# A change to a kernel

A Trainium2 kernel in raw Bass. Each change is traced through the code before it is run; then its result is given, and at the end why.

## The inputs

From the reference program:

~~~python
kernel_name = 'mk_conv_preact_d4_conv_nchw16_r4_758e38'
~~~

The reference program's inputs, by name, type and shape:

~~~text
x: float32 [8, 16, 128, 128]
L0_conv_weights: float32 [16, 16, 3, 3]
L0_conv_biases: float32 [16]
L2_conv_weight: float32 [16, 16, 3, 3]
L3_conv_K: float32 [3, 3, 16, 16]
~~~

## The kernel

This version passes the check below. Parts that the changes do not touch are left out, as marked.

~~~python
import concourse.bass as bass
import numpy as np
from concourse import mybir
from contextlib import ExitStack
B, C, H, W = 8, 16, 128, 128
G = 8
GC = C // G
EPS = 1e-5
TAPS = 3
WIN = 8
OUT_ROWS = WIN - TAPS + 1
NBLK = -(-H // OUT_ROWS)
LAST_ROW = H + 1 - WIN
OP = OUT_ROWS * C
FULL = (NBLK - 1) * OUT_ROWS
SPLIT_G = [(0, 4), (4, 4), (8, 4), (12, 4), (16, 4), (20, 2)]
NG = len(SPLIT_G)
WN = TAPS * OP
NMAT = 4
ROUNDS = C // (2 * NMAT)
NCHK = C // NMAT
STEPS = 5
K_IDENT = 0
K_SEL = K_IDENT + 128
K_RES = K_SEL + 128
K_TAP = K_RES + WN
K_HOT = K_TAP + TAPS * OUT_ROWS
K_EDGE = K_HOT + G
K_SHARE = K_EDGE + 4
K_ALL = K_SHARE + 4
# ... lines 31 to 35 left out
    row, ch = q // C, q % C
# ... lines 37 to 51 left out
    for dy in range(TAPS):
# ... lines 53 to 61 left out
def at(per, b, n=0):
    return b * per + n
def wait(eng, sem, value):
    if isinstance(value, int) and value <= 0:
        return
    eng.wait_ge(sem, value)
def build(nc, x, w0, b0, w2, w3, consts, y, rows_dram):
    f32, f32r = mybir.dt.float32, mybir.dt.float32r
    ALU, ACT, AX = mybir.AluOpType, mybir.ActivationFunctionType, mybir.AxisListType
    ctx = ExitStack()
    with ctx:
        def sb(name, shape, dt=f32):
            return ctx.enter_context(nc.sbuf_tensor(name, shape, dt))
        def pb(name, shape):
            return ctx.enter_context(nc.psum_tensor(name, shape, f32))
        def sem(name):
            return ctx.enter_context(nc.semaphore(name))
# ... lines 79 to 132 left out
        cA, cC = Conv("A", w0), Conv("C", w2)
        cD = Conv("D", w3, cA.d)
# ... lines 135 to 137 left out
        x1 = sb("x1", [H, C, W])
        x2 = sb("x2", [H, C, W])
        DN = sb("DN", [H, C, W])
        st = sb("st", [128, G, 6])
        dev = sb("dev", [128, 2, G * 2])
        tB = sb("tB", [128, 6, G])
        tC = sb("tC", [128, 6, G])
        pick = sb("pick", [128, 2, G])
        R = [[sb(f"R{s}{j}", [128, NMAT, 128]) for j in range(2)] for s in range(2)]
        V = [sb(f"V{ch}", [128, NMAT, 128]) for ch in range(NCHK)]
        U = [sb(f"U{ch}", [128, NMAT, 128]) for ch in range(NCHK)]
        sums = sb("sums", [128, 2, C])
# ... lines 150 to 154 left out
        R_ps = [pb(f"R_ps{s}", [128, NMAT, 128]) for s in range(2)]
        V_ps = [pb(f"V_ps{s}", [128, NMAT, 128]) for s in range(2)]
        win_ps = pb("win_ps", [128, 512])
        row_ps = pb("row_ps", [128, 512])
        s_xsp = sem("x_loaded_by_sp")
        s_xsp1, s_xpool1 = sem("x_1_loaded_by_sp"), sem("x_1_loaded_by_pool")
        s_x1 = sem("x1_rows_loaded")
        s_x1_pool = sem("x1_rows_0_1_loaded_by_pool")
        sB_bn, sB_sum, sB_ve, sB_sd = (sem(f"rows_B_{n}") for n in ("stat", "sum", "var", "sqrt"))
        sC_bn, sC_sum, sC_ve, sC_sd = (sem(f"rows_C_{n}") for n in ("stat", "sum", "var", "sqrt"))
        s_chainB = sem("chain_B")
# ... lines 166 to 169 left out
        s_V0 = sem("V0_ready")
# ... lines 171 to 176 left out
        s_R0 = sem("R0_ready")
        s_Rp = sem("R_product")
        s_Vp = sem("V_product")
        s_R = sem("R_ready")
        s_V = sem("V_ready")
        s_U = sem("U_ready")
        s_keep = sem("x1_kept")
        s_xs = sem("x2_stored")
        s_x2 = sem("x2_ready")
        s_ycol = sem("y_column_ready")
# ... lines 187 to 192 left out
        SP_X, POOL_X = (0, 1, 2, 5), (3, 4)
        SP_ROWS, POOL_ROWS = (0, 2, 3, 5), (1, 4)
        SP_Y, POOL_Y = (0, 2, 4, 5), (1, 3)
# ... lines 196 to 198 left out
        n_x1, n_x1_pool = NBLK, windows_of(POOL_ROWS)
# ... lines 200 to 202 left out
        n_y = NBLK
        def x1_moved(b):
            return at(16 * n_x1, b, -16 * n_x1_pool * (1 if isinstance(b, int) and b == 1 else 2))
        def load_x(eng, b, g):
# ... lines 207 to 220 left out
        def rows_from_windows(eng, b, g, done=s_x1, first=0):
# ... lines 222 to 270 left out
        TAIL = [(k0, k1, min(k1 // SPLIT_G[0][1] + 1, NG)) for k0, k1 in ((0, 9), (9, 18), (18, NBLK))]
# ... lines 272 to 317 left out
        def col(c, j, n=1, rows=128):
            return c.col[0:rows, j:j + n]
        NWIN_1, NWIN_2, NWIN_3 = 3, 8, 5
        NWIN = NWIN_1 + NWIN_2 + NWIN_3 + 2
# ... lines 322 to 328 left out
        def win_stats_1(dve, c, b, *parts):
            n, last = (n_x3 if c is cD else n_x), NBLK // 3
            tail = is_tail(c, b)
            rows, src = (OP, cC.out) if tail else (128, c.win)
            for part in parts:
                turn = b if c is cD or (isinstance(b, int) and b == 0) else b - 1
                if c is cA1 and part < 2:
                    dve.wait_ge(*((s_xsp1, 16 * n_xs_sp), (s_xpool1, 16 * n))[part])
                elif c is cA and part == 0:
                    dve.wait_ge(s_xsp, at(16 * n_xs_sp, turn, 16 * n_xs_sp))
                elif not tail and c is not cA1 and part == (1 if c is cA else 0):
                    dve.wait_ge(c.s_win, at(16 * n, turn, 16 * n))
                for j in (range(3), range(3, 6), range(6, last))[part]:
                    if tail:
                        dve.wait_ge(cC.s_out, at(NG, b, (3 * j + 2) // SPLIT_G[0][1] + 1))
                    dve.bn_stats(c.bn[0:rows, j, :], src[:, 3 * j:3 * j + 3, :])
                if part == 2:
                    link = Chain(dve, c.s_chain, NWIN, b)
                    link(dve.bn_stats(c.bn[0:rows, last, :], src[:, NBLK - 1, :]))
                    dve.memset(col(c, SPARE), 0.0)
                    dve.bn_aggr(c.mv[0:rows, 0, :], c.bn[0:rows, 0:last, :])
                    link(dve.bn_aggr(c.mv[0:rows, 1, :], c.bn[0:rows, last, :]))
                    shares(dve, link, c, b, c.mv[0:rows, 0, 0:1], c.mv[0:rows, 1, 0:1])
                    assert link.n == NWIN_1
        def win_stats_2(dve, c, b):
            link = Chain(dve, c.s_chain, NWIN, b, NWIN_1)
            rows = OP if is_tail(c, b) else 128
            dve.wait_ge(c.s_sum, at(2, b, 1))
            link(dve.tensor_copy(col(c, MEAN), win_ps[:, 0:1]))
            dev2 = col(c, DEV, 2, rows=rows)
            link(dve.tensor_scalar(dev2, c.mv[0:rows, :, 0], col(c, MEAN, rows=rows), None, ALU.subtract))
            link(dve.tensor_tensor(dev2, dev2, dev2, ALU.mult))
            link(dve.tensor_tensor(dev2, dev2, c.mv[0:rows, :, 1], ALU.add))
            shares(dve, link, c, b, col(c, DEV, rows=rows), col(c, DEV + 1, rows=rows))
            link(dve.tensor_scalar(col(c, ADD, 2), edge_drop, col(c, MEAN), None, ALU.mult))
            link(dve.tensor_scalar(col(c, NEG), col(c, MEAN), -1.0, None, ALU.mult))
            if is_tail(c, b):
                dve.wait_ge(s_tail[0], 16 * n_tail[0])
            first = dve.tensor_scalar(c.win[:, 0, :], c.win[:, 0, :], edge_keep[:, 0:1], col(c, ADD),
                                      ALU.mult, ALU.add)
            if is_tail(c, b):
                first.then_inc(s_first, 1)
            if c is not cD:
                link(dve.tensor_tensor(col(c, OUTB, rows=OP), col(c, MEAN, rows=OP), bias[:, :], ALU.add))
            else:
                link(dve.tensor_copy(col(c, OUTB), col(c, MEAN)))
            if is_tail(c, b):
                dve.wait_ge(s_first, 1)
                dve.memset(col(c, SPARE), 0.0).then_inc(c.s_fix, 1)
            else:
                last_window(dve, c).then_inc(c.s_fix, 1)
            assert link.n == NWIN_1 + NWIN_2
# ... lines 381 to 383 left out
        def win_stats_3(dve, c, b):
            link = Chain(dve, c.s_chain, NWIN, b, NWIN_1 + NWIN_2)
            dve.wait_ge(c.s_sum, at(2, b, 2))
            dve.tensor_scalar(col(c, VE), win_ps[:, 1:2], EPS, None, ALU.add).then_inc(c.s_ve, 1)
            dve.wait_ge(c.s_sd, at(1, b, 1))
            newton(dve, link, col(c, INV), col(c, VE), col(c, SD), col(c, T1), col(c, T2))
        def win_weights(dve, c, b):
            conv_weights(dve, Chain(dve, c.s_chain, NWIN, b, NWIN - 2), c, b, col(c, INV))
# ... lines 392 to 400 left out
        def low_parts(dve, c, b, g):
            k0, kn = SPLIT_G[g]
            dve.wait_ge(c.s_dh, at(NG, b, g + 1))
            dve.scalar_tensor_tensor(c.d[:, 1, k0:k0 + kn, 1:W + 1], c.win[:, k0:k0 + kn, :], col(c, MEAN),
                                     c.d[:, 0, k0:k0 + kn, 1:W + 1].bitcast(f32),
                                     ALU.subtract, ALU.subtract).then_inc(c.s_dl, 1)
        def high_parts(act, c, b, g):
            k0, kn = SPLIT_G[g]
            if c is cD:
                if isinstance(b, int) and b + 2 >= B:
                    act.wait_ge(cA.s_acc, at(NG, B))
                else:
                    act.wait_ge(cA.s_acc, at(NG, b + 2, g + 1))
            if is_tail(c, b) and g == 2:
                act.wait_ge(s_tail[1], 16 * n_tail[1])
            if is_tail(c, b) and g == 4:
                act.wait_ge(s_tail[2], 16 * n_tail[2])
            if is_tail(c, b) and g == 5:
                act.wait_ge(s_last, 1)
            if g == 0:
                act.wait_ge(c.s_fix, at(1, b, 1))
                if c is not cA1:
                    wait(act, c.s_acc, at(NG, b))
                if c is cC and isinstance(b, int) and b == 0:
                    act.wait_ge(cA.s_acc, 2 * NG)
                if c is cA:
                    wait(act, cD.s_acc, at(NG, b - 2))
                if c is cC:
                    act.wait_ge(c.s_win, at(16 * n_x2, b, 16 * n_x2))
            act.activation(c.d[:, 0, k0:k0 + kn, 1:W + 1], c.win[:, k0:k0 + kn, :], ACT.Identity,
                           bias=col(c, NEG)).then_inc(c.s_dh, 1)
        def win_mean(pe, c, b):
            rows = OP if is_tail(c, b) else 128
            pe.wait_ge(c.s_stat, at(2, b, 1))
            pe.matmul(win_ps[:, 0:1], same_group[0:rows, :], col(c, SUM, rows=rows), start=True, stop=True)\
                .then_inc(c.s_sum, 1)
        def win_var(pe, c, b):
            rows = OP if is_tail(c, b) else 128
            pe.wait_ge(c.s_stat, at(2, b, 2))
            pe.matmul(win_ps[:, 1:2], same_group[0:rows, :], col(c, SUM, rows=rows), start=True, stop=True)\
                .then_inc(c.s_sum, 1)
        NROW = 4 + 5
        def row_stats_1(dve, rows, s_bn, half):
            for g in range(half * G // 2, (half + 1) * G // 2):
                ins = dve.bn_stats(st[:, g, :], rows[:, GC * g:GC * (g + 1), :])
            if half == 1:
                ins.then_inc(s_bn, 1)
        def row_stats_2(dve, link, s_bn, s_sum, t, b):
            mean = t[:, 0, :]
            halves = st[:, :, :].rearrange("p g (a t) -> p (g a) t", t=3)
            dve.wait_ge(s_bn, at(2, b, 1))
            dve.wait_ge(s_sum, at(2, b, 1))
            link(dve.tensor_reduce(mean, row_ps[:, 0:2 * G].rearrange("p (g a) -> p g a", a=2), AX.X, ALU.add))
            d, sq = dev[:, 0, :], dev[:, 1, :]
            link(dve.tensor_tensor(d.rearrange("p (g a) -> p g a", a=2),
                                   halves[:, :, 1].rearrange("p (g a) -> p g a", a=2),
                                   mean.unsqueeze(2).broadcast_to([128, G, 2]), ALU.subtract))
            link(dve.scalar_tensor_tensor(sq, d, float(GC * W // 2), d, ALU.mult, ALU.mult))
            dve.tensor_tensor(sq, sq, halves[:, :, 2], ALU.add).then_inc(s_bn, 1)
        def row_stats_3(dve, link, s_sum, s_ve, t, b):
            dve.wait_ge(s_sum, at(2, b, 2))
            link(dve.tensor_reduce(t[:, 4, :], row_ps[:, 2 * G:4 * G].rearrange("p (g a) -> p g a", a=2),
                                   AX.X, ALU.add))
            dve.tensor_scalar(t[:, 2, :], t[:, 4, :], EPS, None, ALU.add).then_inc(s_ve, 1)
# ... lines 465 to 467 left out
        def row_mean(pe, s_bn, s_sum, b):
            pe.wait_ge(s_bn, at(2, b, 1))
            pe.matmul(row_ps[:, 0:2 * G], ones_mean[:, :],
                      st[:, :, :].rearrange("p g (a t) -> p (g a) t", t=3)[:, :, 1],
                      start=True, stop=True).then_inc(s_sum, 1)
        def row_var(pe, s_bn, s_sum, b):
            pe.wait_ge(s_bn, at(2, b, 2))
            pe.matmul(row_ps[:, 2 * G:4 * G], ones_var[:, :], dev[:, 1, :], start=True, stop=True)\
                .then_inc(s_sum, 1)
        def conv_group(pe, c, b, g, prev, beside=False):
            k0, kn = SPLIT_G[g]
            if g == 0:
                pe.wait_ge(c.s_w, at(1, b, 1))
            pe.wait_ge(c.s_dl, at(NG, b, g + 1))
            if c is cC:
                pe.wait_ge(s_pad, at(NG, b, g + 1))
            if beside and g < 2:
                pe.wait_ge(s_V0, at(NCHK, b + 1, 2 + g + 1))
            elif g >= 2:
                pe.wait_ge(c.s_out, at(NG, b, g - 1))
            elif prev is not None:
                pe.wait_ge(prev[0].s_out, at(NG, prev[1], NG - 1 + g))
            n = 0
            for dx in range(TAPS):
                for wp, dp in ((0, 0), (0, 1), (1, 0)):
                    ins = pe.matmul(conv_ps[g % 2][0:OP, 0:kn, :], c.w[:, wp, dx * OP:(dx + 1) * OP],
                                    c.d[:, dp, k0:k0 + kn, dx:dx + W], start=n == 0, stop=n == 8)
                    n += 1
            ins.then_inc(c.s_acc, 1)
        def conv_out(act, c, b, g):
            k0, kn = SPLIT_G[g]
            act.wait_ge(c.s_acc, at(NG, b, g + 1))
            if g == 0:
                if c is cA and not (isinstance(b, int) and b == 0):
                    act.wait_ge(s_x1, x1_moved(b))
                if c is cC and isinstance(b, int) and b == 0:
                    act.wait_ge(s_x1, x1_moved(2))
                    act.wait_ge(s_x1_pool, 2 * 16 * n_x1_pool)
                if c is cC:
                    wait(act, cD.s_win, at(16 * n_x3, b))
                    wait(act, s_ycol, at(1, b))
                    wait(act, s_yrow, at(16, b))
                if c is cD:
                    wait(act, s_y, at(16 * n_y, b))
            wn = W - 1 if c is cD else W
            act.activation(c.out[:, k0:k0 + kn, 0:wn], conv_ps[g % 2][0:OP, 0:kn, 0:wn], ACT.Identity,
                           bias=col(c, OUTB, rows=OP)).then_inc(c.s_out, 1)
        def copy_column(pool, out, in_):
            p, *n = out.shape
            ones = ones_all[0:p, 0:int(np.prod(n))]
            if len(n) == 3:
                ones = ones.rearrange("p (a k o) -> p a k o", a=n[0], o=1)
            else:
                ones = ones.unsqueeze(2)
            return pool.tensor_tensor(out, in_, ones, ALU.mult)
        def y_column(pool, i):
            pool.wait_ge(cC.s_out, at(NG, i, NG))
            wait(pool, s_y, at(16 * n_y, i))
            copy_column(pool, cD.out[:, :, W - 1:W], cC.out[:, :, W - 1:W]).then_inc(s_ycol, 1)
        per_R = NCHK * (STEPS - 1)
        per_V = NCHK * (STEPS - 1)
        per_Vp = NCHK * STEPS
        T_ps = [V_ps[0], V_ps[1], conv_ps[0], conv_ps[1]]
        def n_R(r, k, s):
            return 2 * (STEPS - 1) * r + 2 * k + s + 1
        def n_Vp(r, k, s):
            return 2 * STEPS * r + 2 * k + s + 1
        def sp_cycle(sp, i, prev, nxt, nxt2):
            if prev:
                windows_from_windows(sp, i - 1)
# ... lines 538 to 553 left out
        def pe_gram(pe, b, ch):
            s = ch % 2
            if ch >= 2:
                pe.wait_ge(s_R, at(per_R, b, n_R(0, STEPS - 2, s)))
            for m in range(NMAT):
                ins = pe.matmul(R_ps[s][:, m, :], DN[:, NMAT * ch + m, :], DN[:, NMAT * ch + m, :],
                                start=True, stop=True)
            ins.then_inc(s_Gr, 1)
        def pe_norms(pe, b, prev, nxt):
            wait(pe, s_x2, at(NCHK, b))
            for ch in range(NCHK):
                if ch == NCHK - 1:
# ... lines 566 to 572 left out
                for m in range(NMAT):
                    ins = pe.transpose(T_ps[ch][:, m, :], DN[:, NMAT * ch + m, :], ident)
                ins.then_inc(s_T, 1)
            pe_gram(pe, b, 1)
            for g in range(NG):
# ... lines 578 to 585 left out
                if g == 3:
                    pe.wait_ge(s_dg, at(1, b, 1))
                    pe.matmul(row_ps[:, 256:256 + 2 * C], ones_all[0:2 * C, :], diag[:, :],
                              start=True, stop=True).then_inc(s_nB, 1)
        def pe_step(pe, b, r, k):
            for s in range(2):
                ch = 2 * r + s
                Rk = R[s][(k + r) % 2]
                if k == 0:
                    pe.wait_ge(s_R0, at(NCHK, b, ch + 1))
                    pe.wait_ge(s_V0, at(NCHK, b, ch + 1))
                    if r > 0:
                        pe.wait_ge(s_x2, at(NCHK, b, ch - 1))
                else:
                    pe.wait_ge(s_R, at(per_R, b, n_R(r, k - 1, s)))
                if k < STEPS - 1:
                    for m in range(NMAT):
                        ins = pe.matmul(R_ps[s][:, m, :], Rk[:, m, :], Rk[:, m, :], start=True, stop=True)
                    ins.then_inc(s_Rp, 1)
                elif r + 1 < ROUNDS:
                    pe_gram(pe, b, ch + 2)
                if k > 0:
                    pe.wait_ge(s_V, at(per_V, b, n_R(r, k - 1, s)))
                for m in range(NMAT):
                    ins = pe.matmul(V_ps[s][:, m, :], Rk[:, m, :], V[ch][:, m, :], start=True, stop=True)
                ins.then_inc(s_Vp, 1)
        def pe_cycle(pe, i, prev, nxt, nxt2):
            pe_norms(pe, i, prev, nxt)
            if nxt and prev:
                win_var(pe, cA, i + 1)
            for k in range(STEPS):
                pe_step(pe, i, 0, k)
            for g in range(NG):
                if prev and nxt:
                    conv_group(pe, cA, i + 1, g, (cC, i - 1))
                if prev and nxt and g == 2:
                    win_mean(pe, cD, i - 1)
                if prev and nxt and g == 4:
                    win_var(pe, cD, i - 1)
            for k in range(STEPS):
                pe_step(pe, i, 1, k)
                if not nxt and k == 0:
                    win_mean(pe, cD, i - 1)
                if not nxt and k == 1:
                    win_var(pe, cD, i - 1)
                if nxt and k == (3 if prev else 4):
                    row_mean(pe, sB_bn, sB_sum, i + 1)
            if nxt:
                row_var(pe, sB_bn, sB_sum, i + 1)
            for g in range(NG):
                if prev:
                    conv_group(pe, cD, i - 1, g, (cA, i + 1) if nxt else (cC, i - 1))
                if g == 2:
                    row_mean(pe, sC_bn, sC_sum, i)
                if g == 3:
                    row_var(pe, sC_bn, sC_sum, i)
        def pe_end(pe):
            i = B - 1
            for g in range(NG):
                conv_group(pe, cC, i, g, (cD, i - 1))
            win_mean(pe, cD, i)
            win_var(pe, cD, i)
            for g in range(NG):
                conv_group(pe, cD, i, g, (cC, i))
        def act_sqrt(act, s_ve, s_sd, out, in_, b):
            act.wait_ge(s_ve, at(1, b, 1))
            act.activation(out, in_, ACT.Sqrt).then_inc(s_sd, 1)
        def act_norms(act, b, prev, nxt):
            for ch in range(NCHK):
                act.wait_ge(s_T, at(NCHK, b, ch + 1))
                act.activation(V[ch][:, :, :], T_ps[ch][:, :, :], ACT.Copy).then_inc(s_V0, 1)
            for g in range(NG):
                if prev and g < 2:
# ... lines 659 to 663 left out
                    high_parts(act, cA, b + 1, g - 3)
        def act_step(act, b, r, k, s):
            act.wait_ge(s_Rp, at(per_R, b, n_R(r, k, s)))
            if k > 0:
                act.wait_ge(s_Vp, at(per_Vp, b, n_Vp(r, k - 1, s)))
            act.activation(R[s][(k + 1 + r) % 2][:, :, :], R_ps[s][:, :, :], ACT.Copy).then_inc(s_R, 1)
        def win_sqrt(act, c, b):
            act_sqrt(act, c.s_ve, c.s_sd, col(c, SD), col(c, VE), b)
        def keep_x1(act, b):
            wait(act, s_xs, at(16 * n_xs, b))
            c1 = NMAT * NCHK // 2
            act.activation(x2[:, c1:C, :], x1[:, c1:C, :], ACT.Copy).then_inc(s_keep, 1)
        def act_cycle(act, i, prev, nxt, nxt2):
            act_norms(act, i, prev, nxt)
            for k in range(STEPS - 1):
                act_step(act, i, 0, k, 0)
                act_step(act, i, 0, k, 1)
                if nxt and prev and k == 0:
                    win_sqrt(act, cA, i + 1)
                    high_parts(act, cA, i + 1, 3)
                if nxt and prev and k == 1:
                    high_parts(act, cA, i + 1, 4)
                    high_parts(act, cA, i + 1, 5)
                if k == 2:
                    keep_x1(act, i)
            for g in range(NG):
                if nxt and prev:
                    conv_out(act, cA, i + 1, g)
                if nxt and prev and g == 4:
                    win_sqrt(act, cD, i - 1)
            for k in range(STEPS - 1):
                act_step(act, i, 1, k, 0)
                act_step(act, i, 1, k, 1)
                if prev:
                    if k == 2 and not nxt:
                        win_sqrt(act, cD, i - 1)
                    if k >= 1:
                        high_parts(act, cD, i - 1, 2 * k - 2)
                        high_parts(act, cD, i - 1, 2 * k - 1)
            for g in range(NG):
                if prev:
                    conv_out(act, cD, i - 1, g)
                if nxt and g == 0:
                    act_sqrt(act, sB_ve, sB_sd, tB[:, 3, :], tB[:, 2, :], i + 1)
                if g == 3:
                    act_sqrt(act, sC_ve, sC_sd, tC[:, 3, :], tC[:, 2, :], i)
            high_parts(act, cC, i, 0)
            high_parts(act, cC, i, 1)
        def act_end(act):
# ... lines 713 to 722 left out
        NROW_B = NROW + 1
        perB = NROW_B + 5
# ... lines 725 to 758 left out
        def dve_R0(dve, b, ch):
            s = ch % 2
            dve.wait_ge(s_Gr, at(NCHK, b, ch + 1))
            if ch >= 2:
                dve.wait_ge(s_Vp, at(per_Vp, b, n_Vp(0, STEPS - 2, s)))
            for m in range(NMAT):
                ins = dve.scalar_tensor_tensor(R[s][ch // 2][:, m, :], R_ps[s][:, m, :],
                                               scl[:, 1, NMAT * ch + m:NMAT * ch + m + 1], ident,
                                               ALU.mult, ALU.subtract)
            ins.then_inc(s_R0, 1)
        def dve_step(dve, b, r, k, s):
            ch = 2 * r + s
            dve.wait_ge(s_Vp, at(per_Vp, b, n_Vp(r, k, s)))
            if k == 0:
                dve.wait_ge(s_V0s, at(NCHK, b, ch + 1))
                if ch == 0:
                    dve.wait_ge(s_sc, at(1, b, 1))
                for m in range(NMAT):
                    ins = dve.scalar_tensor_tensor(V[ch][:, m, :], V_ps[s][:, m, :],
                                                   scl[:, 3, NMAT * ch + m:NMAT * ch + m + 1],
                                                   U[ch][:, m, :], ALU.mult, ALU.add)
                ins.then_inc(s_V, 1)
            elif k < STEPS - 1:
                dve.wait_ge(s_V, at(per_V, b, n_R(r, k - 1, s)))
                dve.tensor_tensor(V[ch][:, :, :], V_ps[s][:, :, :], V[ch][:, :, :], ALU.add).then_inc(s_V, 1)
            else:
                dve.wait_ge(s_U, at(NCHK, b, ch + 1))
                if ch == 0:
                    wait(dve, s_xs, at(16 * n_xs, b))
                dve.tensor_tensor(x2[:, NMAT * ch:NMAT * (ch + 1), :], V_ps[s][:, :, :],
                                  U[ch][:, :, :], ALU.add).then_inc(s_x2, 1)
        def dve_rows_C_mean(dve, link, b):
            row_stats_2(dve, link, sC_bn, sC_sum, tC, b)
# ... lines 792 to 801 left out
        def dve_rows_B_end(dve, link, b):
            row_stats_4(dve, link, sB_sd, tB, b)
            link(dve.tensor_tensor(tB[:, 4, :], tB[:, 2, :], tB[:, 1, :], ALU.mult))
            assert link.n == NROW_B, link.n
        def stationary(dve, c, dy):
            base = c.base[:, :].rearrange("p (x r c) -> p x r c", x=TAPS, r=OUT_ROWS)
            tmp = c.scaled[:, :].rearrange("p (x r c) -> p x r c", x=TAPS, r=OUT_ROWS)
            n = (cA, cC, cD).index(c) * (2 * TAPS - 1) + (2 * dy if dy else 1)
            dve.tensor_tensor(
                tmp if dy else base,
                c.compact[:, dy, :, :].unsqueeze(2).broadcast_to([128, TAPS, OUT_ROWS, C]),
                tap_mask[:, dy, :].unsqueeze(1).unsqueeze(3).broadcast_to([128, TAPS, OUT_ROWS, C]),
                ALU.mult).then_inc(s_toep, 1)
            dve.wait_ge(s_toep, n)
            if dy:
                dve.tensor_tensor(base, base, tmp, ALU.add).then_inc(s_toep, 1)
                dve.wait_ge(s_toep, n + 1)
        def dve_cycle(dve, i, prev, nxt, nxt2):
            dve_norms(dve, i, prev, nxt)
            if nxt and prev:
                low_parts(dve, cA, i + 1, 0)
                low_parts(dve, cA, i + 1, 1)
            for k in range(STEPS):
                for s in range(2):
                    dve_step(dve, i, 0, k, s)
                    if not prev and 1 <= k < 1 + TAPS:
                        step = 2 * (k - 1) + s
                        stationary(dve, (cC, cD)[step // TAPS], step % TAPS)
                    if nxt and (k, s) == (0, 1) and prev:
                        win_stats_3(dve, cA, i + 1)
                    if nxt and (k, s) == (1, 0) and prev:
                        win_weights(dve, cA, i + 1)
                    if nxt and prev and (1, 1) <= (k, s) <= (3, 0):
                        low_parts(dve, cA, i + 1, 2 * k + s - 1)
                    if prev and (k, s) == (3, 1):
                        win_stats_1(dve, cD, i - 1, 0)
            if prev and nxt:
                win_stats_1(dve, cD, i - 1, 1, 2)
            dve_R0(dve, i, 2)
            dve_R0(dve, i, 3)
            if prev and nxt:
# ... lines 843 to 846 left out
                win_stats_3(dve, cD, i - 1)
                win_weights(dve, cD, i - 1)
            if not nxt:
                win_stats_1(dve, cD, i - 1, 1, 2)
            for k in range(STEPS):
                for s in range(2):
                    dve_step(dve, i, 1, k, s)
                    if nxt2 and (k, s) in ((0, 1), (1, 0)):
                        win_stats_1(dve, cA, i + 2, 1 + k)
                    if not prev and (k, s) == (3, 0):
                        dve.wait_ge(s_x1, x1_moved(i + 2))
                        dve.wait_ge(s_x1_pool, 2 * 16 * n_x1_pool)
                        row_stats_1(dve, x1, sB_bn, 0)
                    if not prev and (k, s) == (3, 1):
                        row_stats_1(dve, x1, sB_bn, 1)
                    if prev and nxt and (k, s) == (1, 1):
                        dve.wait_ge(s_x1, x1_moved(i + 2))
                        row_stats_1(dve, x1, sB_bn, 0)
                    if prev and nxt and (k, s) == (2, 0):
                        row_stats_1(dve, x1, sB_bn, 1)
                    if not nxt and (k, s) == (1, 0):
                        win_stats_2(dve, cD, i - 1)
                    if not nxt and (k, s) == (2, 1):
                        win_stats_3(dve, cD, i - 1)
                    if not nxt and (k, s) == (3, 0):
                        win_weights(dve, cD, i - 1)
                    if prev and (k, s) == (2, 1):
                        low_parts(dve, cD, i - 1, 0)
                    if prev and nxt and (k, s) == (3, 1):
                        link_B = Chain(dve, s_chainB, perB, i + 1)
                        row_stats_2(dve, link_B, sB_bn, sB_sum, tB, i + 1)
                    if prev and (k, s) == (3, 1):
                        low_parts(dve, cD, i - 1, 1)
                    if prev and (k, s) == (4, 0):
                        low_parts(dve, cD, i - 1, 2)
            if not prev:
                link_B = Chain(dve, s_chainB, perB, i + 1)
                row_stats_2(dve, link_B, sB_bn, sB_sum, tB, i + 1)
                dve.wait_ge(sB_bn, at(2, i + 1, 2))
            dve.wait_ge(s_x2, at(NCHK, i, NCHK))
            row_stats_1(dve, x2, sC_bn, 0)
            if nxt:
                row_stats_3(dve, link_B, sB_sum, sB_ve, tB, i + 1)
            row_stats_1(dve, x2, sC_bn, 1)
            if prev:
                low_parts(dve, cD, i - 1, 3)
                low_parts(dve, cD, i - 1, 4)
            link = Chain(dve, s_chainC, perRC, i)
            dve_rows_C_mean(dve, link, i)
            if prev:
                low_parts(dve, cD, i - 1, 5)
            row_stats_3(dve, link, sC_sum, sC_ve, tC, i)
            if nxt:
                dve_rows_B_end(dve, link_B, i + 1)
            dve_rows_C_weights(dve, link, i)
            low_parts(dve, cC, i, 0)
            low_parts(dve, cC, i, 1)
        def dve_end(dve):
# ... lines 905 to 917 left out
        def pool_DN(pool, b):
            pool.wait_ge(sB_bn, at(2, b, 2))
            wait(pool, s_Gr, at(NCHK, b))
            for ch in range(NCHK):
# ... lines 922 to 927 left out
        def pool_pads(pool, b, *groups):
            for g in groups:
                k0, kn = SPLIT_G[g]
                pool.wait_ge(cC.s_dl, at(NG, b, g + 1))
                d = cC.d[:, :, k0:k0 + kn, :]
                copy_column(pool, d[:, :, :, 0:1], d[:, :, :, W:W + 1].bitcast(f32))
                copy_column(pool, d[:, :, :, W + 1:W + 2], d[:, :, :, 1:2].bitcast(f32)).then_inc(s_pad, 1)
        def pool_add(pool, b, ch):
            pool.wait_ge(s_V, at(per_V, b, n_R(ch // 2, STEPS - 2, ch % 2)))
            if ch == 2:
                pool.wait_ge(s_keep, at(1, b, 1))
            kept = x1 if ch < 2 else x2
            pool.tensor_tensor(U[ch][:, :, :], V[ch][:, :, :], kept[:, NMAT * ch:NMAT * (ch + 1), :],
                               ALU.add).then_inc(s_U, 1)
        def pool_cycle(pool, i, prev, nxt, nxt2):
            if prev:
                pool_pads(pool, i - 1, 2, 3, 4, 5)
            for ch in range(NCHK):
                pool.wait_ge(s_sc, at(1, i, 1))
                pool.tensor_tensor(U[ch][:, :, :], V[ch][:, :, :],
                                   scl[:, 2, NMAT * ch:NMAT * (ch + 1)].unsqueeze(2)
                                   .broadcast_to([128, NMAT, 128]), ALU.mult).then_inc(s_V0s, 1)
            if prev:
                y_column(pool, i - 1)
            pool_add(pool, i, 0)
            pool_add(pool, i, 1)
            if not prev:
                for g in POOL_ROWS:
                    rows_from_windows(pool, i + 1, g, s_x1_pool, POOL_ROWS[0])
            elif nxt2:
                for g in POOL_X:
                    load_x(pool, i + 2, g)
            pool_add(pool, i, 2)
            pool_add(pool, i, 3)
            if nxt:
                pool_DN(pool, i + 1)
            pool_pads(pool, i, 0, 1)
        def cycles(eng, cycle):
# ... lines 966 to 1095 left out
def kernel(x, L0_conv_weights, L0_conv_biases, L2_conv_weight, L3_conv_K):
# ... lines 1097 to 1109 left out
    args = [nc.dram_tensor(n, a.shape, mybir.dt.from_np(a.dtype), kind="ExternalInput").ap()
            for n, a in arrays.items()]
    y = nc.dram_tensor("y", (B, C, H, W), mybir.dt.float32, kind="ExternalOutput").ap()
    rows_dram = nc.dram_tensor("rows_dram", (H + 2, C, W), mybir.dt.float32, kind="Internal").ap()
# ... lines 1114 to 1117 left out
~~~

## The check

Each version is built for the chip and then run in the instruction-level simulator with its race detector on. The run must end, and the outputs must be finite and agree with the reference within bounds. A version can fail by a data race, a semaphore race, a deadlock, NaN or inf, wrong values, a read of memory that it has not written, or a refusal by the build. The simulator fills memory that was never written with NaN and refuses most reads of bytes that still belong to an earlier tile.

## Change 1, to the kernel above

~~~diff
--- before.py
+++ after.py
@@ -19,7 +19,8 @@
 NMAT = 4
 ROUNDS = C // (2 * NMAT)
 NCHK = C // NMAT
-STEPS = 5
+POWERS = 4
+APPLIED = 4
 K_IDENT = 0
 K_SEL = K_IDENT + 128
 K_RES = K_SEL + 128
@@ -143,7 +144,8 @@
         tB = sb("tB", [128, 6, G])
         tC = sb("tC", [128, 6, G])
         pick = sb("pick", [128, 2, G])
-        R = [[sb(f"R{s}{j}", [128, NMAT, 128]) for j in range(2)] for s in range(2)]
+        RX, RY, RY2, RZ, RZ2, RC, VT = ([sb(f"{n}{s}", [128, NMAT, 128]) for s in range(2)]
+                                        for n in ("RX", "RY", "RY2", "RZ", "RZ2", "RC", "VT"))
         V = [sb(f"V{ch}", [128, NMAT, 128]) for ch in range(NCHK)]
         U = [sb(f"U{ch}", [128, NMAT, 128]) for ch in range(NCHK)]
         sums = sb("sums", [128, 2, C])
@@ -180,6 +182,9 @@
         s_R = sem("R_ready")
         s_V = sem("V_ready")
         s_U = sem("U_ready")
+        s_half = sem("y_plus_y2_ready")
+        s_E = sem("z_plus_z2_ready")
+        s_C3 = sem("y_y2_z_ready")
         s_keep = sem("x1_kept")
         s_xs = sem("x2_stored")
         s_x2 = sem("x2_ready")
@@ -524,14 +529,16 @@
             pool.wait_ge(cC.s_out, at(NG, i, NG))
             wait(pool, s_y, at(16 * n_y, i))
             copy_column(pool, cD.out[:, :, W - 1:W], cC.out[:, :, W - 1:W]).then_inc(s_ycol, 1)
-        per_R = NCHK * (STEPS - 1)
-        per_V = NCHK * (STEPS - 1)
-        per_Vp = NCHK * STEPS
+        per_R = NCHK * POWERS
+        per_V = NCHK * (APPLIED - 1)
+        per_Vp = NCHK * APPLIED
         T_ps = [V_ps[0], V_ps[1], conv_ps[0], conv_ps[1]]
         def n_R(r, k, s):
-            return 2 * (STEPS - 1) * r + 2 * k + s + 1
-        def n_Vp(r, k, s):
-            return 2 * STEPS * r + 2 * k + s + 1
+            return 2 * POWERS * r + 2 * k + s + 1
+        def n_V(r, j, s):
+            return 2 * (APPLIED - 1) * r + 2 * j + s + 1
+        def n_Vp(r, j, s):
+            return 2 * APPLIED * r + 2 * j + s + 1
         def sp_cycle(sp, i, prev, nxt, nxt2):
             if prev:
                 windows_from_windows(sp, i - 1)
@@ -554,7 +561,7 @@
         def pe_gram(pe, b, ch):
             s = ch % 2
             if ch >= 2:
-                pe.wait_ge(s_R, at(per_R, b, n_R(0, STEPS - 2, s)))
+                pe.wait_ge(s_R, at(per_R, b, n_R(0, POWERS - 1, s)))
             for m in range(NMAT):
                 ins = pe.matmul(R_ps[s][:, m, :], DN[:, NMAT * ch + m, :], DN[:, NMAT * ch + m, :],
                                 start=True, stop=True)
@@ -587,34 +594,43 @@
                     pe.wait_ge(s_dg, at(1, b, 1))
                     pe.matmul(row_ps[:, 256:256 + 2 * C], ones_all[0:2 * C, :], diag[:, :],
                               start=True, stop=True).then_inc(s_nB, 1)
-        def pe_step(pe, b, r, k):
+        def products(pe, out, lhsT, rhs, done):
+            for m in range(NMAT):
+                ins = pe.matmul(out[:, m, :], lhsT[:, m, :], rhs[:, m, :], start=True, stop=True)
+            ins.then_inc(done, 1)
+        def pe_square(pe, b, r):
             for s in range(2):
                 ch = 2 * r + s
-                Rk = R[s][(k + r) % 2]
-                if k == 0:
-                    pe.wait_ge(s_R0, at(NCHK, b, ch + 1))
-                    pe.wait_ge(s_V0, at(NCHK, b, ch + 1))
-                    if r > 0:
-                        pe.wait_ge(s_x2, at(NCHK, b, ch - 1))
+                pe.wait_ge(s_R0, at(NCHK, b, ch + 1))
+                pe.wait_ge(s_V0, at(NCHK, b, ch + 1))
+                if r > 0:
+                    pe.wait_ge(s_x2, at(NCHK, b, ch - 1))
+                products(pe, R_ps[s], RX[s], RX[s], s_Rp)
+                products(pe, V_ps[s], RX[s], V[ch], s_Vp)
+        def pe_power(pe, b, r, k):
+            for s in range(2):
+                pe.wait_ge(s_R, at(per_R, b, n_R(r, k - 1, s)))
+                products(pe, R_ps[s], (RY, RY, RZ)[k - 1][s], (RY, RY2, RZ)[k - 1][s], s_Rp)
+        def pe_apply(pe, b, r, j):
+            for s in range(2):
+                ch = 2 * r + s
+                if j == 1:
+                    pe.wait_ge(s_R, at(per_R, b, n_R(r, POWERS - 1, s)))
                 else:
-                    pe.wait_ge(s_R, at(per_R, b, n_R(r, k - 1, s)))
-                if k < STEPS - 1:
-                    for m in range(NMAT):
-                        ins = pe.matmul(R_ps[s][:, m, :], Rk[:, m, :], Rk[:, m, :], start=True, stop=True)
-                    ins.then_inc(s_Rp, 1)
-                elif r + 1 < ROUNDS:
-                    pe_gram(pe, b, ch + 2)
-                if k > 0:
-                    pe.wait_ge(s_V, at(per_V, b, n_R(r, k - 1, s)))
-                for m in range(NMAT):
-                    ins = pe.matmul(V_ps[s][:, m, :], Rk[:, m, :], V[ch][:, m, :], start=True, stop=True)
-                ins.then_inc(s_Vp, 1)
+                    pe.wait_ge((s_E, s_C3)[j - 2], at(NCHK, b, ch + 1))
+                pe.wait_ge(s_V, at(per_V, b, n_V(r, j - 1, s)))
+                products(pe, V_ps[s], (RZ2, RX, RC)[j - 1][s], V[ch] if j == 1 else VT[s], s_Vp)
         def pe_cycle(pe, i, prev, nxt, nxt2):
             pe_norms(pe, i, prev, nxt)
             if nxt and prev:
                 win_var(pe, cA, i + 1)
-            for k in range(STEPS):
-                pe_step(pe, i, 0, k)
+            pe_square(pe, i, 0)
+            for k in range(1, POWERS):
+                pe_power(pe, i, 0, k)
+            for j in range(1, APPLIED):
+                pe_apply(pe, i, 0, j)
+                if j < 3:
+                    pe_gram(pe, i, j + 1)
             for g in range(NG):
                 if prev and nxt:
                     conv_group(pe, cA, i + 1, g, (cC, i - 1))
@@ -622,22 +638,30 @@
                     win_mean(pe, cD, i - 1)
                 if prev and nxt and g == 4:
                     win_var(pe, cD, i - 1)
-            for k in range(STEPS):
-                pe_step(pe, i, 1, k)
-                if not nxt and k == 0:
+            beside = (cA, i + 1) if nxt else (cC, i - 1)
+            pe_square(pe, i, 1)
+            for k in range(1, POWERS):
+                pe_power(pe, i, 1, k)
+                if not nxt and k == 1:
                     win_mean(pe, cD, i - 1)
-                if not nxt and k == 1:
+                if not nxt and k == 2:
                     win_var(pe, cD, i - 1)
-                if nxt and k == (3 if prev else 4):
-                    row_mean(pe, sB_bn, sB_sum, i + 1)
+            for j in range(1, APPLIED):
+                pe_apply(pe, i, 1, j)
+                if prev and j < 3:
+                    conv_group(pe, cD, i - 1, j - 1, beside)
             if nxt:
-                row_var(pe, sB_bn, sB_sum, i + 1)
-            for g in range(NG):
+                row_mean(pe, sB_bn, sB_sum, i + 1)
+                if not prev:
+                    row_var(pe, sB_bn, sB_sum, i + 1)
+            for g in range(2, NG):
                 if prev:
-                    conv_group(pe, cD, i - 1, g, (cA, i + 1) if nxt else (cC, i - 1))
-                if g == 2:
+                    conv_group(pe, cD, i - 1, g, beside)
+                if prev and nxt and g == 2:
+                    row_var(pe, sB_bn, sB_sum, i + 1)
+                if g == 4:
                     row_mean(pe, sC_bn, sC_sum, i)
-                if g == 3:
+                if g == 5:
                     row_var(pe, sC_bn, sC_sum, i)
         def pe_end(pe):
             i = B - 1
@@ -664,9 +688,7 @@
                     high_parts(act, cA, b + 1, g - 3)
         def act_step(act, b, r, k, s):
             act.wait_ge(s_Rp, at(per_R, b, n_R(r, k, s)))
-            if k > 0:
-                act.wait_ge(s_Vp, at(per_Vp, b, n_Vp(r, k - 1, s)))
-            act.activation(R[s][(k + 1 + r) % 2][:, :, :], R_ps[s][:, :, :], ACT.Copy).then_inc(s_R, 1)
+            act.activation((RY, RY2, RZ, RZ2)[k][s][:, :, :], R_ps[s][:, :, :], ACT.Copy).then_inc(s_R, 1)
         def win_sqrt(act, c, b):
             act_sqrt(act, c.s_ve, c.s_sd, col(c, SD), col(c, VE), b)
         def keep_x1(act, b):
@@ -675,38 +697,37 @@
             act.activation(x2[:, c1:C, :], x1[:, c1:C, :], ACT.Copy).then_inc(s_keep, 1)
         def act_cycle(act, i, prev, nxt, nxt2):
             act_norms(act, i, prev, nxt)
-            for k in range(STEPS - 1):
+            for k in range(POWERS):
                 act_step(act, i, 0, k, 0)
                 act_step(act, i, 0, k, 1)
                 if nxt and prev and k == 0:
                     win_sqrt(act, cA, i + 1)
                     high_parts(act, cA, i + 1, 3)
-                if nxt and prev and k == 1:
-                    high_parts(act, cA, i + 1, 4)
-                    high_parts(act, cA, i + 1, 5)
-                if k == 2:
-                    keep_x1(act, i)
+            if nxt and prev:
+                high_parts(act, cA, i + 1, 4)
+                high_parts(act, cA, i + 1, 5)
+            keep_x1(act, i)
             for g in range(NG):
                 if nxt and prev:
                     conv_out(act, cA, i + 1, g)
+                if nxt and prev and g >= 3:
+                    high_parts(act, cD, i - 1, g - 3)
                 if nxt and prev and g == 4:
                     win_sqrt(act, cD, i - 1)
-            for k in range(STEPS - 1):
+            for k in range(POWERS):
                 act_step(act, i, 1, k, 0)
                 act_step(act, i, 1, k, 1)
-                if prev:
-                    if k == 2 and not nxt:
-                        win_sqrt(act, cD, i - 1)
-                    if k >= 1:
-                        high_parts(act, cD, i - 1, 2 * k - 2)
-                        high_parts(act, cD, i - 1, 2 * k - 1)
+                if k == 2 and not nxt:
+                    win_sqrt(act, cD, i - 1)
+            for g in range(NG):
+                if prev and not (nxt and g < 3):
+                    high_parts(act, cD, i - 1, g)
             for g in range(NG):
                 if prev:
                     conv_out(act, cD, i - 1, g)
-                if nxt and g == 0:
+                if nxt and g == 2:
                     act_sqrt(act, sB_ve, sB_sd, tB[:, 3, :], tB[:, 2, :], i + 1)
-                if g == 3:
-                    act_sqrt(act, sC_ve, sC_sd, tC[:, 3, :], tC[:, 2, :], i)
+            act_sqrt(act, sC_ve, sC_sd, tC[:, 3, :], tC[:, 2, :], i)
             high_parts(act, cC, i, 0)
             high_parts(act, cC, i, 1)
         def act_end(act):
@@ -760,16 +781,16 @@
             s = ch % 2
             dve.wait_ge(s_Gr, at(NCHK, b, ch + 1))
             if ch >= 2:
-                dve.wait_ge(s_Vp, at(per_Vp, b, n_Vp(0, STEPS - 2, s)))
+                dve.wait_ge(s_Vp, at(per_Vp, b, n_Vp(0, 2, s)))
             for m in range(NMAT):
-                ins = dve.scalar_tensor_tensor(R[s][ch // 2][:, m, :], R_ps[s][:, m, :],
+                ins = dve.scalar_tensor_tensor(RX[s][:, m, :], R_ps[s][:, m, :],
                                                scl[:, 1, NMAT * ch + m:NMAT * ch + m + 1], ident,
                                                ALU.mult, ALU.subtract)
             ins.then_inc(s_R0, 1)
-        def dve_step(dve, b, r, k, s):
+        def dve_step(dve, b, r, j, s):
             ch = 2 * r + s
-            dve.wait_ge(s_Vp, at(per_Vp, b, n_Vp(r, k, s)))
-            if k == 0:
+            dve.wait_ge(s_Vp, at(per_Vp, b, n_Vp(r, j, s)))
+            if j == 0:
                 dve.wait_ge(s_V0s, at(NCHK, b, ch + 1))
                 if ch == 0:
                     dve.wait_ge(s_sc, at(1, b, 1))
@@ -778,9 +799,9 @@
                                                    scl[:, 3, NMAT * ch + m:NMAT * ch + m + 1],
                                                    U[ch][:, m, :], ALU.mult, ALU.add)
                 ins.then_inc(s_V, 1)
-            elif k < STEPS - 1:
-                dve.wait_ge(s_V, at(per_V, b, n_R(r, k - 1, s)))
-                dve.tensor_tensor(V[ch][:, :, :], V_ps[s][:, :, :], V[ch][:, :, :], ALU.add).then_inc(s_V, 1)
+            elif j < APPLIED - 1:
+                dve.wait_ge(s_V, at(per_V, b, n_V(r, 0, s)))
+                dve.tensor_tensor(VT[s][:, :, :], V_ps[s][:, :, :], V[ch][:, :, :], ALU.add).then_inc(s_V, 1)
             else:
                 dve.wait_ge(s_U, at(NCHK, b, ch + 1))
                 if ch == 0:
@@ -821,22 +842,26 @@
             if nxt and prev:
                 low_parts(dve, cA, i + 1, 0)
                 low_parts(dve, cA, i + 1, 1)
-            for k in range(STEPS):
-                for s in range(2):
-                    dve_step(dve, i, 0, k, s)
-                    if not prev and 1 <= k < 1 + TAPS:
-                        step = 2 * (k - 1) + s
-                        stationary(dve, (cC, cD)[step // TAPS], step % TAPS)
-                    if nxt and (k, s) == (0, 1) and prev:
-                        win_stats_3(dve, cA, i + 1)
-                    if nxt and (k, s) == (1, 0) and prev:
-                        win_weights(dve, cA, i + 1)
-                    if nxt and prev and (1, 1) <= (k, s) <= (3, 0):
-                        low_parts(dve, cA, i + 1, 2 * k + s - 1)
-                    if prev and (k, s) == (3, 1):
-                        win_stats_1(dve, cD, i - 1, 0)
+            dve_step(dve, i, 0, 0, 0)
+            dve_step(dve, i, 0, 0, 1)
+            if not prev:
+                for c in (cC, cD):
+                    for dy in range(TAPS):
+                        stationary(dve, c, dy)
+            if nxt and prev:
+                win_stats_3(dve, cA, i + 1)
+                win_weights(dve, cA, i + 1)
+                for g in range(2, 5):
+                    low_parts(dve, cA, i + 1, g)
+            dve_step(dve, i, 0, 1, 0)
+            dve_step(dve, i, 0, 1, 1)
+            if nxt and prev:
+                low_parts(dve, cA, i + 1, 5)
+            for j in range(2, APPLIED):
+                dve_step(dve, i, 0, j, 0)
+                dve_step(dve, i, 0, j, 1)
             if prev and nxt:
-                win_stats_1(dve, cD, i - 1, 1, 2)
+                win_stats_1(dve, cD, i - 1, 0, 1, 2)
             dve_R0(dve, i, 2)
             dve_R0(dve, i, 3)
             if prev and nxt:
@@ -847,57 +872,53 @@
                 win_stats_3(dve, cD, i - 1)
                 win_weights(dve, cD, i - 1)
             if not nxt:
-                win_stats_1(dve, cD, i - 1, 1, 2)
-            for k in range(STEPS):
-                for s in range(2):
-                    dve_step(dve, i, 1, k, s)
-                    if nxt2 and (k, s) in ((0, 1), (1, 0)):
-                        win_stats_1(dve, cA, i + 2, 1 + k)
-                    if not prev and (k, s) == (3, 0):
-                        dve.wait_ge(s_x1, x1_moved(i + 2))
-                        dve.wait_ge(s_x1_pool, 2 * 16 * n_x1_pool)
-                        row_stats_1(dve, x1, sB_bn, 0)
-                    if not prev and (k, s) == (3, 1):
-                        row_stats_1(dve, x1, sB_bn, 1)
-                    if prev and nxt and (k, s) == (1, 1):
-                        dve.wait_ge(s_x1, x1_moved(i + 2))
-                        row_stats_1(dve, x1, sB_bn, 0)
-                    if prev and nxt and (k, s) == (2, 0):
-                        row_stats_1(dve, x1, sB_bn, 1)
-                    if not nxt and (k, s) == (1, 0):
-                        win_stats_2(dve, cD, i - 1)
-                    if not nxt and (k, s) == (2, 1):
-                        win_stats_3(dve, cD, i - 1)
-                    if not nxt and (k, s) == (3, 0):
-                        win_weights(dve, cD, i - 1)
-                    if prev and (k, s) == (2, 1):
-                        low_parts(dve, cD, i - 1, 0)
-                    if prev and nxt and (k, s) == (3, 1):
-                        link_B = Chain(dve, s_chainB, perB, i + 1)
-                        row_stats_2(dve, link_B, sB_bn, sB_sum, tB, i + 1)
-                    if prev and (k, s) == (3, 1):
-                        low_parts(dve, cD, i - 1, 1)
-                    if prev and (k, s) == (4, 0):
-                        low_parts(dve, cD, i - 1, 2)
-            if not prev:
+                win_stats_1(dve, cD, i - 1, 0, 1, 2)
+            dve_step(dve, i, 1, 0, 0)
+            dve_step(dve, i, 1, 0, 1)
+            if not nxt:
+                win_stats_2(dve, cD, i - 1)
+                win_stats_3(dve, cD, i - 1)
+                win_weights(dve, cD, i - 1)
+            if prev:
+                low_parts(dve, cD, i - 1, 0)
+                low_parts(dve, cD, i - 1, 1)
+            if nxt2:
+                win_stats_1(dve, cA, i + 2, 1, 2)
+            dve_step(dve, i, 1, 1, 0)
+            dve_step(dve, i, 1, 1, 1)
+            if prev:
+                low_parts(dve, cD, i - 1, 2)
+            if nxt:
+                dve.wait_ge(s_x1, x1_moved(i + 2))
+                if not prev:
+                    dve.wait_ge(s_x1_pool, 2 * 16 * n_x1_pool)
+                row_stats_1(dve, x1, sB_bn, 0)
+            dve_step(dve, i, 1, 2, 0)
+            dve_step(dve, i, 1, 2, 1)
+            if nxt:
+                row_stats_1(dve, x1, sB_bn, 1)
+            if prev:
+                low_parts(dve, cD, i - 1, 3)
+            dve_step(dve, i, 1, 3, 0)
+            dve_step(dve, i, 1, 3, 1)
+            if nxt:
                 link_B = Chain(dve, s_chainB, perB, i + 1)
                 row_stats_2(dve, link_B, sB_bn, sB_sum, tB, i + 1)
                 dve.wait_ge(sB_bn, at(2, i + 1, 2))
             dve.wait_ge(s_x2, at(NCHK, i, NCHK))
             row_stats_1(dve, x2, sC_bn, 0)
+            if prev:
+                low_parts(dve, cD, i - 1, 4)
+            row_stats_1(dve, x2, sC_bn, 1)
+            if prev:
+                low_parts(dve, cD, i - 1, 5)
             if nxt:
                 row_stats_3(dve, link_B, sB_sum, sB_ve, tB, i + 1)
-            row_stats_1(dve, x2, sC_bn, 1)
-            if prev:
-                low_parts(dve, cD, i - 1, 3)
-                low_parts(dve, cD, i - 1, 4)
             link = Chain(dve, s_chainC, perRC, i)
             dve_rows_C_mean(dve, link, i)
-            if prev:
-                low_parts(dve, cD, i - 1, 5)
-            row_stats_3(dve, link, sC_sum, sC_ve, tC, i)
             if nxt:
                 dve_rows_B_end(dve, link_B, i + 1)
+            row_stats_3(dve, link, sC_sum, sC_ve, tC, i)
             dve_rows_C_weights(dve, link, i)
             low_parts(dve, cC, i, 0)
             low_parts(dve, cC, i, 1)
@@ -933,12 +954,25 @@
                 copy_column(pool, d[:, :, :, 0:1], d[:, :, :, W:W + 1].bitcast(f32))
                 copy_column(pool, d[:, :, :, W + 1:W + 2], d[:, :, :, 1:2].bitcast(f32)).then_inc(s_pad, 1)
         def pool_add(pool, b, ch):
-            pool.wait_ge(s_V, at(per_V, b, n_R(ch // 2, STEPS - 2, ch % 2)))
+            pool.wait_ge(s_V, at(per_V, b, n_V(ch // 2, 0, ch % 2)))
             if ch == 2:
                 pool.wait_ge(s_keep, at(1, b, 1))
             kept = x1 if ch < 2 else x2
             pool.tensor_tensor(U[ch][:, :, :], V[ch][:, :, :], kept[:, NMAT * ch:NMAT * (ch + 1), :],
                                ALU.add).then_inc(s_U, 1)
+        def pool_powers(pool, b, r):
+            for s in range(2):
+                ch = 2 * r + s
+                pool.wait_ge(s_R, at(per_R, b, n_R(r, 1, s)))
+                pool.tensor_tensor(RC[s][:, :, :], RY[s][:, :, :], RY2[s][:, :, :], ALU.add).then_inc(s_half, 1)
+            for s in range(2):
+                ch = 2 * r + s
+                pool.wait_ge(s_R, at(per_R, b, n_R(r, 3, s)))
+                pool.tensor_tensor(RX[s][:, :, :], RZ[s][:, :, :], RZ2[s][:, :, :], ALU.add).then_inc(s_E, 1)
+            for s in range(2):
+                ch = 2 * r + s
+                pool.wait_ge(s_half, at(NCHK, b, ch + 1))
+                pool.tensor_tensor(RC[s][:, :, :], RC[s][:, :, :], RZ[s][:, :, :], ALU.add).then_inc(s_C3, 1)
         def pool_cycle(pool, i, prev, nxt, nxt2):
             if prev:
                 pool_pads(pool, i - 1, 2, 3, 4, 5)
@@ -947,10 +981,11 @@
                 pool.tensor_tensor(U[ch][:, :, :], V[ch][:, :, :],
                                    scl[:, 2, NMAT * ch:NMAT * (ch + 1)].unsqueeze(2)
                                    .broadcast_to([128, NMAT, 128]), ALU.mult).then_inc(s_V0s, 1)
+            pool_add(pool, i, 0)
+            pool_add(pool, i, 1)
+            pool_powers(pool, i, 0)
             if prev:
                 y_column(pool, i - 1)
-            pool_add(pool, i, 0)
-            pool_add(pool, i, 1)
             if not prev:
                 for g in POOL_ROWS:
                     rows_from_windows(pool, i + 1, g, s_x1_pool, POOL_ROWS[0])
@@ -959,6 +994,7 @@
                     load_x(pool, i + 2, g)
             pool_add(pool, i, 2)
             pool_add(pool, i, 3)
+            pool_powers(pool, i, 1)
             if nxt:
                 pool_DN(pool, i + 1)
             pool_pads(pool, i, 0, 1)
~~~

### Trace

1. Hunks in order.
 - Constants: `STEPS` becomes `POWERS = 4`, `APPLIED = 4`.
 - SBUF: four `R` tiles become fourteen (`RX, RY, RY2, RZ, RZ2, RC, VT`, two each, 2048 bytes per partition).
 - Semaphores `s_half`, `s_E`, `s_C3` are added.
 - Counts: `per_R` 16, `per_V` 12, `per_Vp` 16, with a new `n_V`.
 - PE: `pe_step` becomes `pe_square`, `pe_power`, `pe_apply`; grams 2 and 3, cD groups 0 and 1 and the row matmuls on `row_ps` move.
 - ACT: `act_step` targets four names; high parts, `keep_x1` and the square roots move.
 - DVE: `dve_R0` writes `RX`, `dve_step` writes `VT`; window and row statistics move, among them `row_stats_3` for B.
 - Pool: `pool_add` waits for an earlier `s_V`, `pool_powers` is new, `y_column` moves.

2. Does the algebra still give the old series? The old product (1+X)(1+X²)(1+X⁴)(1+X⁸)(1+X¹⁶) has powers 0 to 31. Now V1=(1+X)V, y=X², `RY2`=y², `RZ`=z=y³, `RZ2`=z². Apply 1 gives VT=(1+z²)V1. Apply 2 with `RX`=z+z² gives VT=(1+z+z²+z³+z⁴)V1, called T·V1. The last apply gives (y+y²+z)T·V1 + V1, since `pool_add` now forms V1 plus x. zT+1 = T+z⁵, so the total is (1+y+y²)T+z⁵: y powers 0 to 15, X powers 0 to 31. The value is unchanged.

3. Counts. ACT adds 8 to `s_R` per round: `n_R(1,3,1)` = 8+6+2 = 16 = `per_R`. DVE adds 6 to `s_V` per round: `n_V(1,2,1)` = 6+4+2 = 12. PE adds 8 to `s_Vp`: `n_Vp(1,3,1)` = 16. Each new Pool semaphore gets 4 per image, matching `at(NCHK, b, ch + 1)`.

4. Is `RX` overwritten while read? Pool writes z+z² after `n_R(r, 3, s)`. That ACT copy follows the k=3 product, which follows both products of `pe_square` on PE; the Trainium skill's TensorE page says matmuls start and complete in program order. `dve_R0` for channel groups 2 and 3 waits for `n_Vp(0, 2, s)`, the apply that reads the mixed `RX`. For the next image `s_Gr` comes later on PE. Both directions are ordered.

5. Are `RY`, `RY2`, `RZ`, `RZ2`, `RC` free before the next round? PE apply 3 waits for `s_C3`, which follows Pool's reads through `s_half`; apply 2 waits for `s_E`. PE reaches the next square after both, and only then can `s_Rp` let ACT rewrite them. Pool's next first add into `RC` needs `n_R(1,1,s)`, behind apply 3 of round 0. First writes also precede first reads: `n_R(r,1,s)` covers `RY` and `RY2`, and Pool's prior waits for `n_R(r,3,s)` cover `RZ`.

6. `VT`, `V`, `U`. DVE writes `VT` at j=1 and j=2 after the matching `s_Vp`, so PE has finished its previous read. `V[ch]` stays fixed after j=0; `n_V(r, 0, s)` orders its readers. Pool overwrites `U` after that same j=0 instruction has read it. Next image, ACT's rewrite of `V` follows `s_x2` through `pe_norms`, and `s_x2` follows `s_U`. No gap there.

7. PSUM tiles of the solver. `R_ps[s]` is rewritten after the previous `s_R` or `s_R0`; gram 2 and 3 wait for `n_R(0,3,s)`. `V_ps[s]` is rewritten after `s_V`, and at round 1 after `s_x2` value 1 or 2. The bank protections remain.

8. Can the reordered queues deadlock? Middle cycle: Pool does `pool_add` 0 and 1 then the powers, needing only DVE j=0 and ACT copies. DVE waits for high parts 4 after ACT k=3, which needs no DVE work beyond R0. ACT's high cD 0 needs `s_fix`; PE issues `win_mean` for cD after cA group 2, before conv_out 3 is needed. PE conv cD 0 needs low part 0, which DVE issues before step (1,1). Group 1 likewise. Last cycle: PE sends win_mean after power 1 and win_var after power 2; ACT's square root after k=2 is met before high parts. The visible chain advances. Waits in `sp_cycle`, `load_x`, `pe_norms` and left-out lines of `dve_norms` are not judged.

9. Space. Growth is 10×2048 = 20480 bytes per partition. The `Conv` allocations, including what `cA1` owns, are left out, so the total cannot be formed.

10. The row statistics share `row_ps`, 512 fp32, one bank. Means go to columns 0:16, variances to 16:32. Is each DVE read ordered with the next PE write? Before the change DVE ran `row_stats_1(x2, 0)`, then `row_stats_3` for B, then `row_stats_1(x2, 1)`, whose last `bn_stats` increments `sC_bn`. PE's `row_mean(pe, sC_bn, sC_sum, i)` was thus behind B's read.
 Now the order is `row_stats_1(dve, x2, sC_bn, 1)` first and `row_stats_3(dve, link_B, ...)` afterwards. The increment no longer covers B's `tensor_reduce` of `row_ps[:, 2 * G:4 * G]`.

11. Does another wait close it? Cycle i=0: PE runs `row_mean` B, then `row_var` B because `not prev`, then an otherwise empty loop until g=4, where `row_mean` C waits only for `sC_bn` ≥ 1. DVE meets that with half 1 and goes directly to wait for `sB_sum` ≥ 4 (image 1) and read `row_ps[:, 16:32]`. PE writes `row_ps[:, 0:16]` on the same `sC_bn` signal. Neither waits for the other.
 Cycle i=3: conv cD g=4 waits for `s_out` count 3, conv_out 0 to 2. ACT's square root for B, which needs `sB_ve`, comes after conv_out 2 and is not covered. The `s_dl` wait, count 5, is met by low part 4, also before B's read. So the middle cycle is open as well.

12. Do disjoint columns excuse it? The Trainium skill's PSUM page says a TensorE write and a VectorE read on the same bank and quadrant at once is a collision even at disjoint columns; both cover all 128 partitions. The bytes do not overlap, so only a bank-level check sees it.

13. Other row hazards: `dev` and `st`. The wait `sB_bn` ≥ 2(i+1)+2 precedes x2 statistics, and `st`'s PE read is behind `sB_sum`. C's `dev` write follows B's second `sB_sum` wait in `row_stats_3`. `row_var` B follows `sB_bn`'s second increment, which is after the mean was read. These are sound.

14. Weighing: the solver algebra, counts and buffers hold, and no visible deadlock appears. The unordered `row_ps` pair exists on every schedule from cycle 0 and is the first fault met. Remaining doubts are whether the detector treats disjoint columns of a bank as a conflict, and the unseen space total. The forecast is a data race on the `row_ps` bank.

Verdict before the run: it fails with a data race (chance of passing: 36 in 100).

### Result

The version failed with a data race.

~~~text
PsumBankConflict: PSUM bank conflict (core 0): PE WRITE(row_ps) and the earlier DVE READ(row_ps) both use PSUM bank 7, partitions 0-31, and nothing orders them: the earlier instruction is DVE instruction #212 and engine PE is only synchronized with DVE instructions through #211.
Prior Instruction I-2398 : DVE TensorReduce wait:S[rows_B_sum]>=4 out=[dt.float32@tB_set+32:[[48, 128], [1, 8]]] in=[dt.float32@row_ps_set+16:[[512, 128], [2, 8], [1, 2]]] op=AluOpType.add axis=AxisListType.X  update:S[chain_B]++1
Current Instruction I-4438 :  PE Matmult wait:S[rows_C_stat]>=1 out=[dt.float32@row_ps_set:[[512, 128], [1, 16]]] in=[dt.float32@st_set+1:[[48, 128], [3, 16]], dt.float32@ones_mean_set:[[128, 128], [1, 128]]] start_tensor_calc=True stop_tensor_calc=True tile_size=(128, 128) tile_position=(0, 0)  update:S[rows_C_sum]++1
~~~

## Trying a fix

Step 10 found this fault. DVE instruction #212 is the B `row_stats_3` reduction of `row_ps` after `S[rows_B_sum]>=4`; the PE write is C's `row_mean`, released by `S[rows_C_stat]>=1`, which covers DVE only through #211. The reduction must precede that increment.

~~~diff
--- before.py
+++ after.py
@@ -910,9 +910,9 @@
             if prev:
                 low_parts(dve, cD, i - 1, 4)
+            if nxt:
+                row_stats_3(dve, link_B, sB_sum, sB_ve, tB, i + 1)
             row_stats_1(dve, x2, sC_bn, 1)
             if prev:
                 low_parts(dve, cD, i - 1, 5)
-            if nxt:
-                row_stats_3(dve, link_B, sB_sum, sB_ve, tB, i + 1)
             link = Chain(dve, s_chainC, perRC, i)
             dve_rows_C_mean(dve, link, i)
~~~

The `sC_bn` increment now follows B's reduction, so C's `row_mean` cannot meet that read. B's variance product needs only cD groups 0 to 2, whose low parts come earlier, so DVE's earlier wait should not deadlock; low part 5 still precedes C's mean wait. Counts and space are unchanged. The first run stopped early, so a fault in a middle or last cycle, resting on left-out waits, remains the chief risk. Chance of passing: 74 in 100.

The patched version passed the check.

The run confirms that the patched order passes, middle and last cycles included; it was not run on a chip. The patch cures the fault: the read now precedes the increment that releases C's `row_mean`. The second half of the x2 statistics, and on middle cycles low part 5 of cD, now stand behind DVE's wait for B's variance product. The new series, tiles and queue order otherwise stay.

## Why change 1 failed

The deciding rule is the one on the Trainium skill's PSUM page: a TensorE write and a VectorE read of one bank and quadrant must not overlap, whatever the columns. Before the change, B's `row_stats_3` stood ahead of the second half of the x2 statistics, so the signal for C's `row_mean` came from a later DVE instruction than the read.

In the failing version's cycle 0, DVE issues this read right after the instruction that raises the signal, so that read and C's `row_mean` write can overlap on a chip. The skill page says such a collision raises an error and mostly corrupts the reader's data.

The trace in hindsight. Steps 10 to 12 decided it, and they hold.

Step 8 is false where ACT's k=3 "needs no DVE work beyond R0". In the middle cycle `win_sqrt(act, cA, i + 1)` follows k=0 and waits for `s_ve` from DVE's `win_stats_3`. DVE issues that before low parts 2 to 5 of cA, and the earlier low parts 0 and 1 wait only for high parts that ACT issues in `act_norms`, before k=0, so no cycle follows.

Step 14's doubt about disjoint columns is settled: the message names the bank and its partitions, and disjoint columns did not excuse the pair. The patched version keeps the new queues, apart from the moved read, and the new tiles. Its pass therefore also settles in the simulator what step 8 left open on deadlock because of left-out lines.

To carry over. When a PSUM read moves past the instruction whose semaphore releases the next TensorE write, check that some other wait orders the two wherever they share a bank and a quadrant, even if their columns are disjoint.
